# A change to a kernel

A Trainium2 kernel in Tile. Each change is traced through the code before it is run; then its result is given, and at the end why.

## The kernel

This version passes the check below. Parts that the changes do not touch are left out, as marked.

~~~python
# ... lines 1 to 13 stand in the diff
PSUM = bass.MemoryType.PSUM
BEHIND = mybir.DependencyInfo(mybir.DependencyClass.NoSync, mybir.DependencyReason.DATA)
AFTER = mybir.DependencyInfo(mybir.DependencyClass.Sync, mybir.DependencyReason.DATA)
P = 128
H = 16
DH = 8
SLOT = 32
MX = 2 * DH
BG = 4
AG = 2
# ... lines 24 to 37 stand in the diff
    tc: tile.TileContext,
    x: bass.AP,
    ctx_1024: bass.AP,
    g_xattn: bass.AP,
    g_ffn: bass.AP,
    Wqkv: bass.AP,
    bqkv: bass.AP,
    Wqkv_aux: bass.AP,
    bqkv_aux: bass.AP,
    Wo: bass.AP,
    bo: bass.AP,
    g_head: bass.AP,
    gate_w: bass.AP,
    gate_bias: bass.AP,
    We_gate: bass.AP,
    We_up: bass.AP,
    We_down: bass.AP,
    Ws_gate: bass.AP,
    Ws_up: bass.AP,
    Ws_down: bass.AP,
    out: bass.AP,
):
    nc = tc.nc
    B, S, D = x.shape
    NBLK = B // BG
    TB = BG * S
    const = ctx.enter_context(tc.tile_pool(name="const", bufs=1))
    keep = ctx.enter_context(tc.tile_pool(name="keep", bufs=1))
    dram = ctx.enter_context(tc.tile_pool(name="dram", bufs=1, space=bass.MemoryType.DRAM))
    ictx = ExitStack()
    lp = ctx.enter_context(tc.tile_pool(name="lp", bufs=2))
    fix = ctx.enter_context(tc.tile_pool(name="fix", bufs=1))
    work = ctx.enter_context(tc.tile_pool(name="work", bufs=2))
    ps_s = ctx.enter_context(tc.tile_pool(name="ps_s", bufs=3, space=PSUM))
    early = ExitStack()
    ps_m = [early.enter_context(tc.tile_pool(name="ps_m", bufs=2, space=PSUM))]
    ps_y = []
    def bank(name):
        return ps_m[-1].tile([P, 512], F32, tag="m", name=name)
    def banks(name):
        return ps_s.tile([P, 2, 512], F32, tag="s", name=name)
    def share_banks():
        early.close()
        ps_m.append(ctx.enter_context(tc.tile_pool(name="ps_m1", bufs=1, space=PSUM)))
        ps_y.append(ctx.enter_context(tc.tile_pool(name="ps_y", bufs=1, space=PSUM)))
    x_sb = [keep.tile([P, BG, D], F32, name=f"x{bg}") for bg in range(NBLK)]
    ctx_sb_of = {}
    def load_x(a):
        bg, h = divmod(a, BG // AG)
        nc.sync.dma_start(
            out=x_sb[bg][:, ts(h, AG), :],
            in_=x[a * AG : (a + 1) * AG].rearrange("b t d -> t b d"),
        )
    def load_context(a):
        if a * AG < B:
            ctx_sb_of[a] = keep.tile([P, AG, D], F32, tag="ctx", name=f"ctx{a}", bufs=2)
            nc.sync.dma_start(
                out=ctx_sb_of[a], in_=ctx_1024[a * AG : (a + 1) * AG].rearrange("b t d -> t b d")
            )
    init = ictx.enter_context(tc.tile_pool(name="init", bufs=1))
    def load_rows(src, n, name, pool=const):
        t = pool.tile([P, n], F32, name=name)
        nc.sync.dma_start(out=t, in_=src.partition_broadcast(P))
        return t
# ... lines 102 to 109 stand in the diff
        rows = bias[off : off + D].rearrange("(g r e) -> r g e", r=2, e=MX)
# ... lines 111 to 116 stand in the diff
    make_identity(nc, ident)
    warm = banks("warm")
    for n in range(WARM):
        nc.tensor.matmul(warm[:, n % 2, 0:P], ident, ident, start=True, stop=True)
    wpad = const.tile([P, 3, 2, 4, SLOT], F32, name="wpad")
    nc.gpsimd.memset(wpad, 0.0)
    mhalf = const.tile([P, BG], F32, name="mhalf")
    nc.gpsimd.memset(mhalf, -0.5)
    blk = init.tile([P, H, DH], F32, name="blk")
    nc.gpsimd.memset(blk, 1.0)
    for base, step, mult in ((0, -DH, 1), (DH - 1, DH, -1)):
        cleared = nc.gpsimd.affine_select(
            out=blk,
            in_=blk,
            compare_op=ALU.is_ge,
            fill=0.0,
            base=base,
# ... lines 134 to 140 stand in the diff
    nc.vector.tensor_reduce(
        mask, blk[:, :, 0].rearrange("p (g j) -> p j g", j=4), AX.X, ALU.add
    )
    nc.scalar.activation(init.tile([1, 1], F32, name="table"), one, AF.Tanh)
    V = nc.vector
    newest = {}
    def follow(inst, engine):
        if engine in newest:
            tc.add_manual_dep(inst.ins, newest[engine], BEHIND)
        return inst
    def ln_stats(src, mv):
        st = work.tile([P, V.BN_STATS_DIM], F32, tag="bnst", name="bnst", bufs=4)
        V.bn_stats(st, src)
        V.bn_aggr(mv, st)
    def ln_scales(mv, n, name):
        rs = work.tile([P, n], F32, tag=f"rs{n}", name=f"rs_{name}")
        nc.gpsimd.tensor_scalar(rs, mv[:, :, 1], EPS, None, ALU.add)
        k = nc.gpsimd.tensor_tensor(rs, rs, mhalf[:, 0:n], ALU.pow)
        newest["POOL"] = k.ins.name
        return rs
    def normalize(engine, dst, src, mv, rs, i):
        return engine.tensor_scalar(
            dst, src, mv[:, i, 0:1], rs[:, i : i + 1], ALU.subtract, ALU.mult
        )
    for n, (w, off) in enumerate(((wqkv_sb, 0), (wqkv_sb, D), (wqkva_sb, D))):
# ... lines 166 to 174 left out
    def clear_values(n):
        k = follow(nc.gpsimd.memset(vpads[n], 0.0), "POOL")
        tc.add_manual_dep(k.ins, cleared.ins.name, BEHIND)
# ... lines 178 to 181 left out
    def copy_some():
        for qk, bd in copies:
            for r in range(2):
                for j in range(2):
                    if j == 0 and ps_y:
                        nc.scalar.mul(bd[:, r, j, :], qk[:, r], mask[:, j : j + 1])
                    else:
                        nc.gpsimd.tensor_scalar(
                            bd[:, r, j, :], qk[:, r], mask[:, j : j + 1], None, ALU.mult
                        )
        copies.clear()
    parts = {}
    def prepare(a):
        bg, h = divmod(a, BG // AG)
        xs = x_sb[bg][:, ts(h, AG), :]
        ctx_sb = ctx_sb_of.pop(a)
        mv = work.tile([P, AG, 2], F32, tag="mv", name=f"mv{a}")
        for i in range(AG):
            ln_stats(xs[:, i, :], mv[:, i, :])
        rs = ln_scales(mv, AG, f"a{a}")
        yield
        xn = lp.tile([P, AG, D], F32, tag="xn", name=f"xn{a}")
# ... lines 204 to 210 stand in the diff
                nc.tensor.transpose(tp[:, ts((1 - n) * AG + i, P)], src[:, i, :], ident)
        nc.scalar.copy(srcT.rearrange("p k s -> p (k s)"), tp)
        load_context(a + 1)
        if a + 2 < 2 * NBLK:
            load_x(a + 2)
        yield
        qkk = [lp.tile([P, 2, AG * S], F32, tag=f"qk{n}", name=f"qk{a}_{n}") for n in range(3)]
        bds = [lp.tile([P, 2, 2, AG * S], F32, tag=f"bd{n}", name=f"bd{a}_{n}") for n in range(3)]
        vs = vpads[a % 2]
        for n, kind in ((1, 0), (0, 0), (2, 1)):
            pp = bank(f"pp{a}_{n}").rearrange("p (r s) -> p r s", r=2)
            for r in range(2):
                nc.tensor.matmul(
                    pp[:, r],
                    wpad[:, n, r].rearrange("p g e -> p (g e)"),
                    srcT[:, kind],
# ... lines 227 to 229 left out
            if a == 0 and n == 1:
                for k in range(WARM // 2):
                    nc.tensor.matmul(warm[:, k % 2, 0:P], ident, ident, start=True, stop=True)
# ... lines 233 to 240 left out
            else:
                for r in range(2):
                    k = nc.scalar.activation(
# ... lines 244 to 246 left out
                        scale=mask[:, 0:1],
# ... lines 248 to 263 left out
        for kind in range(2):
# ... lines 265 to 289 left out
    gw_sb = init.tile([E, D], F32, name="gw_sb")
# ... lines 291 to 294 left out
    bps = banks("bps")
    for n in range(3):
        for r in range(2):
            nc.tensor.matmul(
                bps[:, 0, n * 2 + r : n * 2 + r + 1],
                bpad[:, n, r].rearrange("p g e -> p (g e)"),
                one,
                start=True,
                stop=True,
            )
    V.tensor_copy(bcol.rearrange("p n r -> p (n r)"), bps[:, 0, 0:6])
    for j in range(2):
        V.tensor_scalar(bcolj[:, j], bcol, mask[:, j : j + 1], None, ALU.mult)
    next(steps)
    clear_values(0)
    next(steps)
# ... lines 311 to 316 stand in the diff
    follow(nc.scalar.activation(tgf, gf, AF.Tanh), "ACT")
    follow(
        V.tensor_scalar(gcoef[:, 1, :], gcoef[:, 1, :], HALF, HALF, ALU.mult, ALU.add), "DVE"
    )
    V.tensor_scalar(gcoef[:, 0, :], gcoef[:, 1, :], -1.0, 1.0, ALU.mult, ALU.add)
    for kind, w in enumerate((wqkv_sb, wqkva_sb)):
        V.tensor_tensor(
            wv_sb[:, kind].rearrange("p (h e) -> p h e", e=DH),
            w[:, 2 * D : 3 * D].rearrange("p (h e) -> p h e", e=DH),
            gcoef[:, kind, :].unsqueeze(2).to_broadcast([P, H, DH]),
            ALU.mult,
        )
# ... lines 329 to 334 stand in the diff
                nc.gpsimd.tensor_tensor(
                    cv[:, kind, r].rearrange("p g (j e) -> p g j e", e=DH),
                    bias.rearrange("p (g r j e) -> p r g j e", r=2, j=2, e=DH)[:, r],
                    gcoef[:, kind, :]
                    .rearrange("p (g r j) -> p r g j", r=2, j=2)[:, r]
                    .unsqueeze(3)
                    .to_broadcast([P, 4, 2, DH]),
                    ALU.mult,
                )
        cvs = init.tile([P, D], F32, name="cvs")
        nc.gpsimd.tensor_tensor(
# ... lines 346 to 348 left out
            ALU.add,
        )
        cps = bank("cps")
        nc.tensor.transpose(cps[:, 0:D], cvs, ident)
        nc.tensor.transpose(cps[:, D : D + E], gw_sb, ident[:E, :E])
        cvT = init.tile([P, D], F32, name="cvT")
        V.tensor_copy(cvT, cps[:, 0:D])
        V.tensor_copy(gwT, cps[:, D : D + E])
        bops = bank("bops")
# ... lines 358 to 363 stand in the diff
    wd_sb = keep.tile([P, NPAIR, D], F32, name="wd_sb")
    wsg_sb = keep.tile([P, F], F32, name="wsg_sb")
    wsu_sb = keep.tile([P, F], F32, name="wsu_sb")
    wsd_sb = keep.tile([F, D], F32, name="wsd_sb")
    def load_experts(e0):
        e1, p0 = e0 + 8, e0 // 2
        yield nc.sync.dma_start(
            out=wg_sb[:, e0:e1, :], in_=We_gate[e0:e1].rearrange("e d f -> d e f")
        )
        yield nc.sync.dma_start(
            out=wu_sb[:, e0:e1, :], in_=We_up[e0:e1].rearrange("e d f -> d e f")
        )
        yield nc.sync.dma_start(
            out=wd_sb[:, p0 : p0 + 4, :],
            in_=We_down[e0:e1].rearrange("(p e) f d -> (e f) p d", e=2),
        )
    def load_shared():
        yield nc.sync.dma_start(out=wsg_sb, in_=Ws_gate)
        yield nc.sync.dma_start(out=wsu_sb, in_=Ws_up)
# ... lines 383 to 389 stand in the diff
        qkk, vs, bds = parts[a]
        return b, kind, i, qkk[0], qkk[1 + kind], vs[:, kind], bds[0], bds[1 + kind]
    nm_of = {}
# ... lines 393 to 399 stand in the diff
                p0 = g * SLOT
                mm = nc.tensor.matmul(
                    sp[g // 2][:, g % 2, 2 * r : 2 * r + 2, :],
                    q[p0 : p0 + SLOT, r, ts(i, S)],
                    kbd[p0 : p0 + SLOT, r, :, ts(i, S)],
                    start=True,
                    stop=True,
                )
        reached[u] = mm.ins.name
        for gp in range(2):
            V.tensor_reduce(
                nm[:, :, 2 * gp : 2 * gp + 2, MX].rearrange("p b g -> p g b"),
                sp[gp],
                AX.X,
# ... lines 414 to 416 left out
        nm_of[u] = nm
    qa_of = {}
    def queries(u):
        b, kind, i, q, k, v, qbd, kbd = unit_parts(u)
        nm = nm_of.pop(u)
# ... lines 422 to 433 left out
    def softmax(u):
        b, kind, i, q, k, v, qbd, kbd = unit_parts(u)
        qa = qa_of.pop(u)
        st = [banks(f"st{u}_{gp}").rearrange("p g (n s) -> p g n s", s=S) for gp in range(2)]
        for r in range(2):
            for g in range(4):
                p0 = g * SLOT
                nc.tensor.matmul(
                    st[g // 2][:, g % 2, 2 * r : 2 * r + 2, :],
                    k[p0 : p0 + SLOT, r, ts(i, S)],
                    qa[p0 : p0 + SLOT, r],
# ... lines 445 to 448 left out
        for gp in range(2):
            pt = work.tile([P, 2, 4, S], F32, tag="pt", name=f"pt{u}_{gp}", bufs=3)
            nc.scalar.activation(pt, st[gp], AF.Exp, scale=1.0 / math.sqrt(DH))
            p_of[u].append(pt)
    osb_of = {}
    def values(u):
        b, kind, i, q, k, v, qbd, kbd = unit_parts(u)
        pt = p_of.pop(u)
        op = bank(f"op{u}").rearrange("p (n s) -> p n s", s=S)
        for r in range(2):
            for j in range(2):
                for g in range(4):
                    nc.tensor.matmul(
                        op[g * SLOT : (g + 1) * SLOT, r],
                        v[:, i, g, 2 * r + j, :],
                        pt[g // 2][:, g % 2, 2 * r + j, :],
                        start=j == 0,
# ... lines 466 to 472 stand in the diff
        ot = bank(f"ot{b}")
        for n in range(4):
            nc.tensor.transpose(ot[:, ts(n, S)], osb[:, n, :], ident)
# ... lines 476 to 482 stand in the diff
            rd.unsqueeze(3).to_broadcast([P, H, 2, DH]),
            ALU.mult,
        )
        return at.rearrange("p n j e -> p (n j e)")
    def mix(b, af):
        mt = bank(f"mt{b}")
        for kind in range(2):
            nc.tensor.matmul(
                mt[:, 0:S], af[:, ts(kind, D)], ident, start=kind == 0, stop=kind == 1
            )
        msb = work.tile([P, S], F32, tag="msb", name=f"msb{b}")
        nc.scalar.copy(msb, mt[:, 0:S])
        return msb
    def project(b, msb):
        bg, i = divmod(b, BG)
        yp = bank(f"yp{b}")
        nc.tensor.matmul(yp[:, 0:D], msb, wo_sb, start=True, stop=True)
# ... lines 500 to 510 stand in the diff
            if i == 1:
                yield False
        yield True
# ... lines 514 to 520 stand in the diff
        lg = bank(f"lg{t}")
        for i in range(BG):
            nc.tensor.matmul(lg[:, ts(i, E)], xt[:, ts(i, P)], gwT, start=True, stop=True)
        s = new([BG, E], "sc")
# ... lines 525 to 533 stand in the diff
        yield False
        v = sb.rearrange("p t (g m) -> p (t g) m", g=NG)
        G = BG * NG
        hi, lo = new([G, 4], "hi4"), new([G, 4], "lo4")
        V.tensor_tensor(hi, v[:, :, 0:4], v[:, :, 4:8], ALU.max)
        V.tensor_tensor(lo, v[:, :, 0:4], v[:, :, 4:8], ALU.min)
        for m in (2, 1):
            h2, l2, mn = new([G, m], f"hi{m}"), new([G, m], f"lo{m}"), new([G, m], f"mn{m}")
# ... lines 542 to 546 left out
            if m == 2:
                yield False
        gs = new([BG, NG], "gs")
        V.tensor_tensor(gs.rearrange("p t g -> p (t g)"), hi[:, :, 0], lo[:, :, 0], ALU.add)
        yield False
        other = gs.unsqueeze(2).to_broadcast([P, BG, NG, NG])
        own = gs.unsqueeze(3).to_broadcast([P, BG, NG, NG])
        gt, eq = new([BG, NG, NG], "gt"), new([BG, NG, NG], "eq")
        V.tensor_tensor(gt, other, own, ALU.is_gt)
        V.tensor_tensor(eq, other, own, ALU.is_equal)
        yield False
        V.tensor_tensor(eq, eq, lower.unsqueeze(1).to_broadcast([P, BG, NG, NG]), ALU.mult)
        V.tensor_tensor(gt, gt, eq, ALU.add)
        yield False
        gm = new([G], "gm")
        V.tensor_reduce(gm, gt.rearrange("p t i j -> p (t i) j"), AX.X, ALU.add)
        V.tensor_scalar(gm, gm, float(TG), None, ALU.is_lt)
        pen = new([G], "pen")
        V.tensor_scalar(pen, gm, BIG, -BIG, ALU.mult, ALU.add)
        yield False
        V.tensor_tensor(v, v, gm.unsqueeze(2).to_broadcast([P, G, E // NG]), ALU.mult)
        V.tensor_tensor(v, v, pen.unsqueeze(2).to_broadcast([P, G, E // NG]), ALU.add)
        yield False
        sel = new([BG, E], "sel")
        for i in range(BG):
            top = rt.tile([P, TOPK], F32, tag="top", name=f"top{t}_{i}", bufs=4)
            V.max(top, sb[:, i, :])
            V.match_replace(sel[:, i, :], top, sb[:, i, :], -3.3e38)
# ... lines 575 to 581 stand in the diff
        V.tensor_reduce(den, tw, AX.X, ALU.add)
        V.tensor_scalar(den, den, 1e-20, None, ALU.add)
# ... lines 584 to 625 stand in the diff
            sums[t] = ps_y[0].tile([P, TB], F32, tag="y", name=f"y{t}")
        nc.tensor.matmul(
            sums[t],
            wd_sb[:, n, :] if n < NPAIR else wsd_sb,
            h if n < NPAIR else h[0:F],
            start=n == NPAIR,
            stop=n == NPAIR - 1,
        )
        if n == NPAIR - 1:
            ysb = hp.tile([P, TB], F32, tag="th", name=f"ysb{t}", bufs=3)
            w = TB // 2 if t == NBLK - 1 else TB
            for k in range(TB // w):
                nc.scalar.activation(
                    ysb[:, ts(k, w)], sums[t][:, ts(k, w)], AF.Identity, scale=tgf
                )
            ended.append((t, ysb, w // P))
    ended = []
    def finish(t, ysb, w):
        yt = bank(f"yt{t}")
        for k in range(BG // w):
            for i in range(k * w, (k + 1) * w):
                nc.tensor.transpose(yt[:, ts(i, P)], ysb[:, ts(i, P)], ident)
            xs = x_sb[t][:, ts(k, w), :]
            V.tensor_tensor(
                xs.rearrange("p t d -> p (t d)"),
                yt[:, ts(k, w * P)],
                xs.rearrange("p t d -> p (t d)"),
                ALU.add,
            )
# ... lines 655 to 669 stand in the diff
    takes_bank = False
    outputs = iter(())
    def route_some(n, free=False):
        nonlocal routed, takes_bank
        for _ in range(n):
            if not routing or takes_bank and not free:
                return
            free = False
            takes_bank = next(routing[0], None)
            if takes_bank is None:
                routing.pop(0)
                routed += 1
                if routed == 1:
                    share_banks()
    def use_bank():
        if ended:
            finish(*ended.pop(0))
        else:
            route_some(1, True)
    def output(b, osb):
        at = divide(b, osb)
        yield
        msb = mix(b, at)
        yield
        project(b, msb)
        if b % BG == BG - 1:
            routing.append(route(b // BG))
    def more(it):
        next(it, None)
    tc_order = ExitStack()
    tc_order.enter_context(
        tc.manual_schedule(
            engines={
                mybir.EngineType.PE,
                mybir.EngineType.Activation,
                mybir.EngineType.DVE,
                mybir.EngineType.Pool,
# ... lines 707 to 713 stand in the diff
        if u % UA == 0 and 0 < u:
            steps = prepare(u // UA + 1) if u < NU - UA else iter(())
        mixed = bool(ps_y)
        if 0 <= u - 1 < NU:
            queries(u - 1)
        if u == 0:
            first, steps = steps, prepare(1)
            more(steps)
            more(steps)
        if u < NU:
            scores_max(u)
        if u == 0:
            finish_gates()
            more(first)
            ictx.close()
# ... lines 729 to 734 stand in the diff
                in_=lower,
                compare_op=ALU.is_gt,
                fill=0.0,
                base=0,
                pattern=[[1, NG], [-1, NG]],
# ... lines 740 to 747 stand in the diff
            more(steps)
            copy_some()
        osb = values(u - 2) if 0 <= u - 2 < NU else None
        if osb is not None:
            outputs = output((u - 2) // 2, osb)
        if 0 <= u - 1 < NU:
            softmax(u - 1)
        if not mixed:
            more(outputs)
            route_some(1)
            if k == 0 < u:
                more(steps)
            if u:
                more(steps)
            copy_some()
            route_some(2)
            if k % 2 == 0:
                use_bank()
            continue
        add_up()
        if k % 2 == 0:
            more(outputs)
        elif k == 1:
            more(steps)
# ... lines 772 to 778 stand in the diff
        elif k == 2:
            more(steps)
        else:
            use_bank()
# ... lines 783 to 789 stand in the diff
        else:
            more(steps)
# ... lines 792 to 811 stand in the diff
    "x",
    "ctx_1024",
    "g_xattn",
    "g_ffn",
    "L0_xattn_Wqkv",
    "L0_xattn_bqkv",
    "L0_xattn_Wqkv_aux",
# ... lines 819 to 832 left out
def kernel(**inputs):
# ... lines 834 to 840 left out
    for name in _INS:
        a = _np.ascontiguousarray(inputs[name])
        arrays[f"in_{name}_dram"] = a
        args.append(
            nc.dram_tensor(
# ... lines 846 to 848 left out
    for i, (shape, dtype) in enumerate(_OUTS):
        dt = _mybir.dt.from_np(_np.dtype(dtype))
        args.append(nc.dram_tensor(f"out_{i}_dram", shape, dt, kind="ExternalOutput").ap())
# ... lines 852 to 856 left out
~~~

## The check

Each version is built for the chip and then run in the instruction-level simulator with its race detector on. The run must end, and the outputs must be finite and agree with the reference within bounds. A version can fail by a data race, a semaphore race, a deadlock, NaN or inf, wrong values, a read of memory that it has not written, or a refusal by the build. The simulator fills memory that was never written with NaN and refuses most reads of bytes that still belong to an earlier tile. Tile gives a tile its slot at its first write; tiles of one tag take their slots in the order in which the code first writes them, while other ready work may be reordered; a deadlock over slots is found when the kernel is built.

## Change 1, to the kernel above

~~~diff
--- before.py
+++ after.py
@@ -1,13 +1,16 @@
 import math
 from contextlib import ExitStack
 from functools import partial
+from itertools import islice
 import concourse.bass as bass
 import concourse.tile as tile
 from concourse import mybir
-from concourse.bass import ts
+from concourse.bass import IndirectOffsetOnAxis, ds, ts
 from concourse.masks import make_identity
 from concourse._compat import with_exitstack
 F32 = mybir.dt.float32
+I32 = mybir.dt.int32
+U32 = mybir.dt.uint32
 AF = mybir.ActivationFunctionType
 ALU = mybir.AluOpType
 AX = mybir.AxisListType
@@ -24,14 +27,23 @@
 E = 64
 F = 64
 NPAIR = E // 2
-PQ = 2
+PQ = 1
+S0 = 1
+ROUNDS = (3, 3)
+DUE = 46
+MORE = 9
 LAG = 2
 WARM = 16
 NG, TG, TOPK = 8, 4, 8
+EG = E // NG
+GP = EG // 2
+ST = 128
+QS = 4
 ROUTE_SCALE = 2.5
 HALF = 0.5
 BIG = 3.0e38
 EPS = 1e-5
+ROUND = 12582912.0
 @with_exitstack
 def gated_block_kernel(
     ctx: ExitStack,
@@ -102,8 +114,8 @@
     bpad = init.tile([1, 3, 2, 4, SLOT], F32, name="bpad")
     nc.vector.memset(bpad, 0.0)
     nc.vector.memset(bpad[:, 1:3, :, :, MX : MX + 1], 1.0)
-    wqkv_sb = const.tile([P, 3 * D], F32, name="wqkv_sb")
-    wqkva_sb = const.tile([P, 3 * D], F32, name="wqkva_sb")
+    wqkv_sb = init.tile([P, 3 * D], F32, name="wqkv_sb")
+    wqkva_sb = init.tile([P, 3 * D], F32, name="wqkva_sb")
     load_x(0)
     nc.scalar.dma_start(out=wqkv_sb, in_=Wqkv)
     for n, (bias, off) in enumerate(((bqkv, 0), (bqkv, D), (bqkv_aux, D))):
@@ -111,6 +123,22 @@
         nc.sync.dma_start(out=bpad[:, n, :, :, 0:MX], in_=rows.unsqueeze(0))
     nc.scalar.dma_start(out=wqkva_sb, in_=Wqkv_aux)
     load_context(0)
+    NW = D + E
+    NT = [-(-(n * TB * TG // ST + NG - 1) // QS) * QS for n in ROUNDS]
+    NQ = [n // QS for n in NT]
+    xslot = [dram.tile([n * ST, NW], F32, tag=f"xs{c}", name=f"xslot{c}") for c, n in enumerate(NT)]
+    yslot = [dram.tile([n * ST, D], F32, tag=f"ys{c}", name=f"yslot{c}") for c, n in enumerate(NT)]
+    S1 = S0 + sum(ROUNDS)
+    between = keep.tile([1, 1], F32, name="between")
+    zero = keep.tile([P, NW], F32, name="zero")
+    nc.gpsimd.memset(zero, 0.0)
+    def clear_slots():
+        for c, n in enumerate(NT):
+            rows = xslot[c].rearrange("(a p r) d -> a p r d", p=P, r=8)
+            for a in range(n * ST // P // 8):
+                yield nc.sync.dma_start(
+                    out=rows[a], in_=zero.unsqueeze(1).to_broadcast([P, 8, NW])
+                )
     one = init.tile([1, 1], F32, name="one")
     nc.vector.memset(one, 1.0)
     ident = const.tile([P, P], F32, name="ident")
@@ -134,7 +162,7 @@
             pattern=[[step, H], [0, DH]],
             channel_multiplier=mult,
         )
-    nmpads = [fix.tile([P, 4, 4, SLOT], F32, name=f"nm{n}") for n in range(3)]
+    nmpads = [fix.tile([P, 4, 4, SLOT], F32, name=f"nm{n}") for n in range(2)]
     for t in nmpads:
         nc.vector.memset(t, 0.0)
     mask = const.tile([P, 4], F32, name="mask")
@@ -204,7 +232,7 @@
         for i in range(AG):
             normalize(nc.gpsimd if a else V, xn[:, i, :], xs[:, i, :], mv, rs, i)
         yield
-        srcT = lp.tile([P, 2, AG * S], F32, tag="srcT", name=f"srcT{a}")
+        srcT = lp.tile([P, 2, AG * S], F32, tag="srcT", name=f"srcT{a}", bufs=1)
         tp = bank(f"tp{a}")
         for n, src in enumerate((ctx_sb, xn)):
             for i in range(AG):
@@ -311,6 +339,7 @@
     next(steps)
     tgx = const.tile([P, 1], F32, name="tgx")
     tgf = const.tile([P, 1], F32, name="tgf")
+    tgf2 = const.tile([P, 1], F32, name="tgf2")
     gcoef = init.tile([P, 2, H], F32, name="gcoef")
     follow(nc.scalar.activation(gcoef[:, 1, :], gh, AF.Tanh, scale=HALF), "ACT")
     follow(nc.scalar.activation(tgx, gx, AF.Tanh), "ACT")
@@ -329,6 +358,7 @@
     next(steps)
     def finish_gates():
         V.tensor_scalar(wo_sb, wo_sb, tgx, None, ALU.mult)
+        V.tensor_scalar(tgf2, tgf, 2.0, None, ALU.mult)
         cv = init.tile([P, 2, 2, 4, MX], F32, name="cv")
         for kind, bias in enumerate((bv_bc, bva_bc)):
             for r in range(2):
@@ -358,6 +388,40 @@
         nc.tensor.matmul(bops[:, 0:D], cvT, wo_sb, start=True, stop=True)
         V.scalar_tensor_tensor(tgbo, bo_bc, tgx, bops[:, 0:D], ALU.mult, ALU.add)
     gwT = const.tile([P, E], F32, name="gwT")
+    ones = const.tile([P, P], F32, name="ones")
+    before = const.tile([P, P], F32, name="before")
+    number = const.tile([P, NG], F32, name="number")
+    tcol = const.tile([P, 1], F32, name="tcol")
+    def count_tables():
+        nc.gpsimd.memset(ones, 1.0)
+        nc.gpsimd.affine_select(
+            out=before,
+            in_=ones,
+            compare_op=ALU.is_gt,
+            fill=0.0,
+            base=0,
+            pattern=[[1, P]],
+            channel_multiplier=-1,
+        )
+        nc.gpsimd.iota(
+            number, [[1, NG]], base=0, channel_multiplier=0, allow_small_or_imprecise_dtypes=True
+        )
+        nc.gpsimd.iota(
+            tcol, [[P, 1]], base=0, channel_multiplier=1, allow_small_or_imprecise_dtypes=True
+        )
+        for c in range(len(ROUNDS)):
+            for k in state[c]:
+                nc.gpsimd.memset(state[c][k], 0.0)
+    place, table, state = [], [], []
+    for c, n in enumerate(ROUNDS):
+        place.append(keep.tile([P, n * BG, TG], U32, name=f"place{c}"))
+        table.append(keep.tile([1, P], I32, name=f"table{c}"))
+        state.append(
+            {
+                k: keep.tile([P, w], F32, tag=f"st_{k}{c}", name=f"{k}{c}")
+                for k, w in (("cnt", NG), ("tiles", NG), ("off", NG), ("used", 1), ("owner", NG))
+            }
+        )
     lower = const.tile([P, NG, NG], F32, name="lower")
     wg_sb = keep.tile([P, E, F], F32, name="wg_sb")
     wu_sb = keep.tile([P, E, F], F32, name="wu_sb")
@@ -383,7 +447,10 @@
         yield nc.sync.dma_start(out=wsd_sb, in_=Ws_down)
     weight_loads = [partial(load_experts, e0) for e0 in range(0, E, 8)] + [load_shared]
     mv2 = [keep.tile([P, BG, 2], F32, tag=f"mv2_{i}", name=f"mv2_{i}") for i in range(NBLK)]
-    w_dram = [dram.tile([E, TB], F32, tag=f"wd{t}", name=f"w_dram{t}") for t in range(NBLK)]
+    w_dram = {
+        t: dram.tile([E, TB], F32, tag=f"wd{t}", name=f"w_dram{t}")
+        for t in (*range(S0), *range(S1, NBLK))
+    }
     def unit_parts(u):
         b, kind = divmod(u, 2)
         a, i = divmod(b, AG)
@@ -393,7 +460,7 @@
     reached = {}
     def scores_max(u):
         b, kind, i, q, k, v, qbd, kbd = unit_parts(u)
-        nm = nmpads[u % 3]
+        nm = nmpads[u % 2]
         sp = [banks(f"sp{u}_{gp}").rearrange("p g (n s) -> p g n s", s=S) for gp in range(2)]
         for r in range(2):
             for g in range(4):
@@ -466,7 +533,7 @@
                         stop=j == 1,
                     )
         if kind == 0:
-            osb_of[b] = work.tile([P, 4, S], F32, tag="osb", name=f"osb{b}")
+            osb_of[b] = work.tile([P, 4, S], F32, tag="osb", name=f"osb{b}", bufs=1)
         nc.scalar.copy(osb_of[b][:, 2 * kind : 2 * kind + 2, :], op[:, 0:2])
         return osb_of.pop(b) if kind else None
     def divide(b, osb):
@@ -476,7 +543,7 @@
         oh = ot.rearrange("p (n e) -> p n e", e=SLOT)
         rd = work.tile([P, H, 2], F32, tag="rd", name=f"rd{b}")
         V.reciprocal(rd, oh[:, :, MX : MX + 2])
-        at = work.tile([P, H, 2, DH], F32, tag="at", name=f"at{b}")
+        at = work.tile([P, H, 2, DH], F32, tag="at", name=f"at{b}", bufs=1)
         V.tensor_tensor(
             at,
             oh[:, :, 0:MX].rearrange("p n (j e) -> p n j e", e=DH),
@@ -500,11 +567,19 @@
         V.tensor_tensor(x_sb[bg][:, i, :], yp[:, 0:D], x_sb[bg][:, i, :], ALU.add)
         ln_stats(x_sb[bg][:, i, :], mv2[bg][:, i, :])
     xT = {}
+    scatters = [[] for _ in ROUNDS]
+    to_scatter = []
+    def scatter_some(n):
+        for _ in range(min(n, len(to_scatter))):
+            f, *a = to_scatter.pop(0)
+            f(*a)
     def route(t):
         def new(shape, tag):
             return rt.tile([P, *shape], F32, tag=tag, name=f"{tag}_{t}")
         rs = ln_scales(mv2[t], BG, f"r{t}")
-        xn = new([BG, D], "xn2")
+        sparse = S0 <= t < S1
+        row = rt.tile([P, BG, NW], F32, tag="row", name=f"row{t}", bufs=2)
+        xn = row[:, :, 0:D]
         yield False
         for i in range(BG):
             normalize(nc.gpsimd, xn[:, i, :], x_sb[t][:, i, :], mv2[t], rs, i)
@@ -514,7 +589,7 @@
         tp = bank(f"xtp{t}")
         for i in range(BG):
             nc.tensor.transpose(tp[:, ts(i, P)], xn[:, i, :], ident)
-        xt = rt.tile([P, TB], F32, tag="xT", name=f"xT{t}", bufs=2)
+        xt = rt.tile([P, TB], F32, tag="xTs" if sparse else "xT", name=f"xT{t}")
         xT[t] = xt
         nc.scalar.copy(xt, tp)
         yield True
@@ -525,9 +600,19 @@
         sf = s.rearrange("p t e -> p (t e)")
         nc.scalar.activation(sf, lg[:, 0 : BG * E], AF.Exp, scale=-1.0)
         yield False
+        if sparse:
+            h = hidden(t, NPAIR)
+            yield False
         V.tensor_scalar(sf, sf, 1.0, None, ALU.add)
         V.reciprocal(s[:, 0:2], s[:, 0:2])
-        yield False
+        yield sparse
+        if sparse:
+            y = bank(f"sh{t}")
+            for i in range(BG):
+                nc.tensor.matmul(y[:, ts(i, D)], h[0:F, ts(i, P)], wsd_sb, start=True, stop=True)
+            xs = x_sb[t].rearrange("p t d -> p (t d)")
+            V.scalar_tensor_tensor(xs, y, tgf, xs, ALU.mult, ALU.add)
+            yield False
         V.reciprocal(s[:, 2:4], s[:, 2:4])
         sb = new([BG, E], "sb")
         V.tensor_tensor(sb, s, gb_bc.unsqueeze(1).to_broadcast([P, BG, E]), ALU.add)
@@ -575,7 +660,7 @@
             if i % 2:
                 yield False
         V.tensor_tensor(sel, sel, sb, ALU.not_equal)
-        tw = new([BG, E], "tw")
+        tw = row[:, :, D:NW]
         V.tensor_tensor(tw, sel, s, ALU.mult)
         yield False
         den = new([BG], "den")
@@ -584,42 +669,267 @@
         V.reciprocal(den, den)
         yield False
         V.tensor_tensor(tw, tw, den.unsqueeze(2).to_broadcast([P, BG, E]), ALU.mult)
-        V.tensor_scalar(tw, tw, HALF * ROUTE_SCALE, None, ALU.mult)
+        V.tensor_scalar(tw, tw, ROUTE_SCALE * (HALF if t < S1 else 1.0), None, ALU.mult)
+        if sparse:
+            yield from find_places(t, gm, row, new)
+            return
         yield True
         wp = bank(f"wp{t}")
         for i in range(BG):
             nc.tensor.transpose(wp[0:E, ts(i, P)], tw[:, i, :], ident)
-        wT = rt.tile([E, TB], F32, tag="wT", name=f"wT{t}")
-        nc.scalar.copy(wT, wp[0:E, :])
-        nc.sync.dma_start(out=w_dram[t], in_=wT)
-        load_weights(t, 0)
+        wT = rt.tile([P, TB], F32, tag="wT", name=f"wT{t}")
+        nc.scalar.copy(wT[0:E], wp[0:E, :])
+        nc.sync.dma_start(out=w_dram[t], in_=wT[0:E])
+    def find_places(t, gm, row, new):
+        c = 0
+        while t - S0 >= sum(ROUNDS[: c + 1]):
+            c += 1
+        t0 = S0 + sum(ROUNDS[:c])
+        st = state[c]
+        sel = gm.rearrange("p (t g) -> p t g", g=NG)
+        pf = new([BG, NG], "pf")
+        V.tensor_copy(pf[:, 0], sel[:, 0])
+        for i in range(1, BG):
+            V.tensor_tensor(pf[:, i], pf[:, i - 1], sel[:, i], ALU.add)
+        yield True
+        pp = bank(f"pos{t}")[:, 0 : (BG + 1) * NG].rearrange("p (t e) -> p t e", e=NG)
+        nc.tensor.matmul(pp[:, 0:BG], before, sel, start=True, stop=False)
+        nc.tensor.matmul(pp[:, 1:BG], ones, pf[:, 0 : BG - 1], start=False, stop=True)
+        nc.tensor.matmul(pp[:, BG], ones, pf[:, BG - 1], start=True, stop=True)
+        yield False
+        pos = new([BG + 1, NG], "pos")
+        V.tensor_copy(pos, pp)
+        nxt, up, more = new([NG], "nxt"), new([NG], "up"), new([NG], "more")
+        V.tensor_tensor(nxt, pos[:, BG], st["cnt"], ALU.add)
+        V.tensor_scalar(up, nxt, 1.0 / ST, 0.5 - 0.5 / ST, ALU.mult, ALU.add)
+        V.tensor_scalar(up, up, ROUND, None, ALU.add)
+        V.tensor_scalar(up, up, ROUND, None, ALU.subtract)
+        V.tensor_tensor(more, up, st["tiles"], ALU.subtract)
+        end, base = new([NG], "end"), new([NG], "base")
+        V.tensor_tensor_scan(end, ones[:, 0:NG], more, st["used"], ALU.mult, ALU.add)
+        V.tensor_tensor(base, end, more, ALU.subtract)
+        yield False
+        offn, thr, shift, diff = (new([NG], k) for k in ("offn", "thr", "shift", "diff"))
+        V.tensor_tensor(offn, base, st["tiles"], ALU.subtract)
+        V.tensor_scalar(offn, offn, float(ST), None, ALU.mult)
+        V.scalar_tensor_tensor(thr, st["tiles"], float(ST), st["cnt"], ALU.mult, ALU.subtract)
+        V.tensor_tensor(shift, st["cnt"], offn, ALU.add)
+        V.tensor_tensor(diff, st["off"], offn, ALU.subtract)
+        yield False
+        def every(a):
+            return a.unsqueeze(1).to_broadcast([P, BG, NG])
+        key, low = new([BG, NG], "key"), new([BG, NG], "low")
+        V.tensor_tensor(low, pos[:, 0:BG], every(thr), ALU.is_lt)
+        V.tensor_tensor(key, pos[:, 0:BG], every(shift), ALU.add)
+        V.tensor_tensor(low, low, every(diff), ALU.mult)
+        V.tensor_tensor(key, key, low, ALU.add)
+        V.scalar_tensor_tensor(key, key, 1.0, sel, ALU.add, ALU.mult)
+        yield False
+        tops = new([BG, TOPK], "tops")
+        for i in range(BG):
+            V.max(tops[:, i, :], key[:, i, :])
+        i0 = (t - t0) * BG
+        V.tensor_scalar(place[c][:, i0 : i0 + BG, :], tops[:, :, 0:TG], -1.0, None, ALU.add)
+        def scatter(i, r):
+            nc.gpsimd.memset(between, 0.0)
+            k = nc.gpsimd.indirect_dma_start(
+                out=xslot[c],
+                out_offset=IndirectOffsetOnAxis(ap=place[c][:, i0 + i, r : r + 1], axis=0),
+                in_=row[:, i, :],
+                in_offset=None,
+            ).ins
+            tc.declare_no_dep(k, group=f"scatter{c}", reason="a place holds one token")
+            tc.add_to_no_dep_group(f"scatter{c}", k)
+            scatters[c].append(k.name)
+        yield False
+        to_scatter.extend((scatter, i, r) for i in range(BG) for r in range(TG))
+        V.scalar_tensor_tensor(diff, more, 0.0, diff, ALU.is_gt, ALU.mult)
+        V.tensor_tensor(st["off"], st["off"], diff, ALU.subtract)
+        V.tensor_copy(st["cnt"], nxt)
+        V.tensor_copy(st["tiles"], up)
+        V.tensor_copy(st["used"], end[:, NG - 1 : NG])
+        own = st["owner"]
+        V.scalar_tensor_tensor(own, base, tcol, own, ALU.is_le, ALU.add)
+        V.scalar_tensor_tensor(own, end, tcol, own, ALU.is_gt, ALU.add)
+        if t + 1 < t0 + ROUNDS[c]:
+            return
+        owner, oc = new([NG], "ownr"), new([1], "oc")
+        V.scalar_tensor_tensor(owner, own, float(ROUNDS[c]), number, ALU.subtract, ALU.mult)
+        V.tensor_reduce(oc, owner, AX.X, ALU.add)
+        yield True
+        orow = bank(f"orow{c}")
+        nc.tensor.matmul(orow[0:1, 0:P], oc, ident, start=True, stop=True)
+        V.tensor_copy(table[c], orow[0:1, 0:P])
     cws = {}
     def load_weights(t, n):
-        cw = hp.tile([P, PQ, TB], F32, tag="cw", name=f"cw{t}_{n}", bufs=3)
-        rows = w_dram[t].rearrange("(n p e) t -> n e p t", p=PQ, e=2)
+        cw = hp.tile([P, TB], F32, tag="cw", name=f"cw{t}_{n}", bufs=3)
         for e in range(2):
             nc.sync.dma_start(
-                out=cw[e * F : (e + 1) * F], in_=rows[n, e].partition_broadcast(F)
+                out=cw[e * F : (e + 1) * F], in_=w_dram[t][2 * n + e].partition_broadcast(F)
             )
         cws[t, n] = cw
+    def shaped(h, gate):
+        return h if len(gate.shape) == 2 else h.rearrange("p (e f) -> p e f", e=EG)
+    def silu_times(name, m, gu, gate, alone, h):
+        th = hp.tile([P, TB], F32, tag="th", name=f"th{name}", bufs=3)
+        if alone:
+            nc.scalar.activation(th[0:m], gu[0:m, 0], AF.Silu)
+        else:
+            nc.scalar.activation(th[0:m], gu[0:m, 0], AF.Tanh, scale=HALF)
+            V.scalar_tensor_tensor(th[0:m], th[0:m], 1.0, gu[0:m, 0], ALU.add, ALU.mult)
+        V.tensor_tensor(th[0:m], gu[0:m, 1], th[0:m], ALU.mult)
+        if gate is None:
+            nc.gpsimd.tensor_scalar(h[0:m], th[0:m], 1.0 if alone else HALF, None, ALU.mult)
+        elif alone:
+            V.tensor_tensor(shaped(h, gate), shaped(th, gate), gate, ALU.mult)
+        else:
+            nc.gpsimd.tensor_tensor(shaped(h, gate), shaped(th, gate), gate, ALU.mult)
+        return h
     def hidden(t, n):
         m = P if n < NPAIR else F
-        if n % PQ == 0 and n < NPAIR and (n // PQ + 1) * PQ < NPAIR:
-            load_weights(t, n // PQ + 1)
+        if n == NPAIR and not S0 <= t < S1:
+            for k in range(2):
+                load_weights(t, k)
+        elif n + 2 < NPAIR:
+            load_weights(t, n + 2)
         gu = banks(f"gu{t}_{n}")
         for i, (wr, ws) in enumerate(((wg_sb, wsg_sb), (wu_sb, wsu_sb))):
             lhsT = wr[:, 2 * n : 2 * n + 2, :].rearrange("p e f -> p (e f)") if n < NPAIR else ws
             nc.tensor.matmul(gu[0:m, i], lhsT, xT[t], start=True, stop=True)
-        th = hp.tile([P, TB], F32, tag="th", name=f"th{t}_{n}", bufs=3)
-        nc.scalar.activation(th[0:m], gu[0:m, 0], AF.Tanh, scale=HALF)
-        V.scalar_tensor_tensor(th[0:m], th[0:m], 1.0, gu[0:m, 0], ALU.add, ALU.mult)
-        V.tensor_tensor(th[0:m], gu[0:m, 1], th[0:m], ALU.mult)
-        h = hp.tile([P, TB], F32, tag="h", name=f"h{t}_{n}", bufs=LAG + 1)
-        if n < NPAIR:
-            nc.gpsimd.tensor_tensor(h, th, cws[t, n // PQ][:, n % PQ, :], ALU.mult)
+        gate = cws.pop((t, n)) if n < NPAIR else None
+        if S0 <= t < S1:
+            h = rt.tile([P, TB], F32, tag="wT", name=f"hs{t}")
         else:
-            nc.gpsimd.tensor_scalar(h[0:m], th[0:m], HALF, None, ALU.mult)
-        return h
+            h = hp.tile([P, TB], F32, tag="h", name=f"h{t}_{n}", bufs=LAG + 1)
+        return silu_times(f"{t}_{n}", m, gu, gate, alone, h)
+    rows_of, parts_of = {}, {}
+    def load_rows_of(c, q):
+        if q >= NQ[c]:
+            return
+        xq = rt.tile([P, QS, NW], F32, tag="xq", name=f"xq{c}_{q}")
+        k = nc.sync.dma_start(
+            out=xq,
+            in_=xslot[c][q * QS * P : (q + 1) * QS * P].rearrange("(a p) d -> p a d", p=P),
+        ).ins
+        for name in scatters[c]:
+            tc.add_manual_dep(k, name, AFTER)
+        rows_of[c, q] = xq
+    def begin_tiles(c, q):
+        xq = rows_of.pop((c, q))
+        v = [
+            nc.tensor.value_load(
+                table[c][0:1, q * QS + a : q * QS + a + 1], min_val=0, max_val=NG - 1
+            )
+            for a in range(QS)
+        ]
+        tp = banks(f"xq{c}_{q}t")
+        for a in range(QS):
+            nc.tensor.transpose(tp[:, 0, ts(a, P)], xq[:, a, 0:D], ident)
+        for a in range(QS):
+            w = xq[:, a, D:NW].rearrange("p (g e) -> p g e", e=EG)
+            nc.tensor.matmul(
+                tp[:, 1, ts(a, EG)],
+                ident,
+                w[:, ds(v[a], 1), :].rearrange("p o e -> p (o e)"),
+                start=True,
+                stop=True,
+            )
+        xt = rt.tile([P, QS * P], F32, tag="xqT", name=f"xqT{c}_{q}", bufs=2)
+        nc.scalar.copy(xt, tp[:, 0])
+        wq = rt.tile([P, QS, EG], F32, tag="wq", name=f"wq{c}_{q}", bufs=2)
+        nc.scalar.copy(wq.rearrange("p a e -> p (a e)"), tp[:, 1, 0 : QS * EG])
+        parts_of[c, q] = [xt, wq, v, None]
+    def group_hidden(c, q, n):
+        if n == 0:
+            parts_of[c, q][3] = alone
+        xt, wq, v, later = parts_of[c, q]
+        gu = banks(f"gu{c}_{q}_{n}")
+        for i, w in enumerate((wg_sb, wu_sb)):
+            w = w.rearrange("p (g e) f -> p g (e f)", g=NG)
+            nc.tensor.matmul(
+                gu[:, i],
+                xt[:, ts(n, P)],
+                w[:, ds(v[n], 1), :].rearrange("p o f -> p (o f)"),
+                start=True,
+                stop=True,
+            )
+        h = hp.tile([P, TB], F32, tag="h", name=f"h{c}_{q}_{n}", bufs=LAG + 1)
+        gate = wq[:, n, :].unsqueeze(2).to_broadcast([P, EG, F])
+        return silu_times(f"{c}_{q}_{n}", P, gu, gate, later, h)
+    def group_turn(c, q, n, h):
+        ht = banks(f"ht{c}_{q}_{n}")
+        for p in range(GP):
+            nc.tensor.transpose(ht[:, 0, ts(p, P)], h[:, ts(p, P)], ident)
+        hs = rt.tile([P, GP * P], F32, tag="hT", name=f"hT{c}_{q}_{n}", bufs=2)
+        nc.scalar.copy(hs, ht[:, 0])
+        return hs
+    def group_down(c, q, n, hs):
+        if n == 0:
+            sums[c, q] = ps_y[0].tile([P, TB], F32, tag="y", name=f"y{c}_{q}")
+        xt, wq, v, later = parts_of[c, q]
+        w = wd_sb.rearrange("p (g n) d -> p g n d", g=NG)
+        for p in range(GP):
+            nc.tensor.matmul(
+                sums[c, q][:, ts(n, D)],
+                hs[:, ts(p, P)],
+                w[:, ds(v[n], 1), p, :].rearrange("p o d -> p (o d)"),
+                start=p == 0,
+                stop=p == GP - 1,
+            )
+        if n < QS - 1:
+            return
+        yo = hp.tile([P, QS * D], F32, tag="th", name=f"yo{c}_{q}", bufs=3)
+        nc.scalar.activation(yo, sums[c, q], AF.Identity, scale=tgf2 if later else tgf)
+        nc.sync.dma_start(
+            out=yslot[c][q * QS * P : (q + 1) * QS * P].rearrange("(a p) d -> p a d", p=P),
+            in_=yo.rearrange("p (a d) -> p a d", a=QS),
+        )
+        del parts_of[c, q]
+        if q == NQ[c] - 1:
+            to_gather.extend([None] * 6 + list(gathers(c)))
+    to_gather = []
+    def gather_some(n):
+        while to_gather and n:
+            n -= 1
+            f = to_gather.pop(0)
+            while f and not f():
+                f = to_gather.pop(0) if to_gather else None
+    def gathers(c):
+        t0 = S0 + sum(ROUNDS[:c])
+        def gather(k, n, r):
+            if n == r == 0:
+                k["yg"] = work.tile([P, 2, TG, D], F32, tag="pt", name=f"yg{c}_{k['i']}", bufs=3)
+            nc.gpsimd.indirect_dma_start(
+                out=k["yg"][:, n, r, :],
+                out_offset=None,
+                in_=yslot[c],
+                in_offset=IndirectOffsetOnAxis(
+                    ap=place[c][:, 2 * k["i"] + n, r : r + 1], axis=0
+                ),
+            )
+            return True
+        def add(k):
+            yg = k["yg"]
+            V.tensor_tensor(yg[:, :, 0:2], yg[:, :, 0:2], yg[:, :, 2:4], ALU.add)
+            V.tensor_tensor(yg[:, :, 0], yg[:, :, 0], yg[:, :, 1], ALU.add)
+            t, i = divmod(t0 * BG + 2 * k["i"], BG)
+            xs = x_sb[t][:, i : i + 2, :]
+            V.tensor_tensor(xs, yg[:, :, 0], xs, ALU.add)
+            b0 = t * BG + i
+            nc.sync.dma_start(out=out[b0 : b0 + 2].rearrange("b t d -> t b d"), in_=xs)
+            return False
+        last = None
+        for i in range(ROUNDS[c] * BG // 2):
+            k = {"i": i}
+            for n in range(2):
+                for r in range(TG):
+                    yield partial(gather, k, n, r)
+                if n == 0 and last:
+                    yield partial(add, last)
+            last = k
+        yield lambda: True
+        yield lambda: True
+        yield partial(add, last)
     sums = {}
     def down(t, n, h):
         if n == NPAIR:
@@ -655,15 +965,54 @@
             b0 = t * BG + k * w
             nc.sync.dma_start(out=out[b0 : b0 + w].rearrange("b t d -> t b d"), in_=xs)
     waiting = []
-    todo = [(t, n) for t in range(NBLK) for n in (NPAIR, *range(NPAIR))]
+    todo = [("all", t, n) for t in range(S0) for n in (NPAIR, *range(NPAIR))]
+    for c in range(len(ROUNDS)):
+        for q in range(NQ[c]):
+            for n in range(GP):
+                todo.append(("part", c, q, n))
+    todo += [("all", t, n) for t in range(S1, NBLK) for n in (NPAIR, *range(NPAIR))]
     routed = 0
+    alone = False
+    clock = 0
+    begun = {}
+    def round_begins():
+        nonlocal clock
+        clock += 1
+        for c in range(len(ROUNDS)):
+            if routed < S0 + sum(ROUNDS[: c + 1]) or to_scatter and c not in begun:
+                continue
+            at = clock - begun.setdefault(c, clock)
+            if at == 1:
+                load_rows_of(c, 0)
+            elif at == 4:
+                begin_tiles(c, 0)
+                load_rows_of(c, 1)
+    def ready(job):
+        if job[0] == "all":
+            return job[1] < routed
+        return job[1] in begun and clock - begun[job[1]] >= 7
     def pair():
-        if todo and todo[0][0] < routed:
-            t, n = todo.pop(0)
-            waiting.append((t, n, hidden(t, n)))
+        if todo and ready(todo[0]):
+            kind, *job = todo.pop(0)
+            if kind == "all":
+                waiting.append((job, hidden(*job)))
+            else:
+                waiting.append((job, group_hidden(*job)))
+                c, q, n = job
+                if n == 0 and q + 1 < NQ[c]:
+                    begin_tiles(c, q + 1)
+                    load_rows_of(c, q + 2)
+    turned = []
     def add_up(lag=LAG):
+        if turned:
+            job, hs = turned.pop()
+            group_down(*job, hs)
         if len(waiting) > lag:
-            down(*waiting.pop(0))
+            job, h = waiting.pop(0)
+            if len(job) == 2:
+                down(*job, h)
+            else:
+                turned.append((job, group_turn(*job, h)))
     NU = 2 * B
     UA = 2 * AG
     routing = []
@@ -707,7 +1056,30 @@
             }
         )
     )
+    clear = clear_slots()
+    credit = 0.0
+    def plan(u):
+        nonlocal credit
+        if not todo or not ready(todo[0]):
+            return ()
+        if todo[0][0] == "all":
+            left, due = sum(j[:2] == todo[0][:2] for j in todo), DUE
+        else:
+            left, due = sum(j[:2] == todo[0][:2] for j in todo), NU + MORE
+        credit += min(4.0, left / max(1, due - u))
+        n = int(credit)
+        credit -= n
+        return ((), (1,), (0, 2), (0, 1, 2), (0, 1, 2, 3))[n]
+    def some_pair(there):
+        if there:
+            pair()
+        scatter_some(1)
+        round_begins()
+        gather_some(1)
     for u in range(NU + 5):
+        if 10 <= u:
+            for k in islice(clear, 1):
+                tc.add_manual_dep(k.ins, reached[min(u, NU) - 1], AFTER)
         if 1 <= u <= len(weight_loads):
             for k in weight_loads[u - 1]():
                 tc.add_manual_dep(k.ins, reached[u - 1], AFTER)
@@ -729,6 +1101,7 @@
             rt = ctx.enter_context(tc.tile_pool(name="rt", bufs=1))
             hp = ctx.enter_context(tc.tile_pool(name="hp", bufs=2))
             clear_values(1)
+            count_tables()
             nc.gpsimd.memset(lower, 1.0)
             nc.gpsimd.affine_select(
                 out=lower,
@@ -740,8 +1113,9 @@
                 channel_multiplier=0,
             )
         k = u % UA
+        turns = plan(u) if mixed else ()
         if mixed:
-            pair()
+            some_pair(0 in turns)
         elif k % 2 == 0:
             more(outputs)
         else:
@@ -772,7 +1146,7 @@
         else:
             use_bank()
         route_some(2)
-        pair()
+        some_pair(1 in turns)
         add_up()
         if k % 2:
             more(outputs)
@@ -783,7 +1157,7 @@
         if k == 0:
             more(steps)
         route_some(1)
-        pair()
+        some_pair(2 in turns)
         add_up()
         if k % 2 == 0:
             more(outputs)
@@ -792,20 +1166,24 @@
         if k == 0:
             more(steps)
         route_some(1)
-        pair()
+        some_pair(3 in turns)
         if k == 3:
             more(steps)
         elif k % 2 == 0:
             use_bank()
         copy_some()
         add_up()
+    alone = True
     while todo:
-        pair()
+        some_pair(True)
         add_up()
         use_bank()
-        route_some(1)
+        route_some(2)
+        if todo and todo[0][0] == "all":
+            gather_some(1)
     while waiting:
         add_up(0)
+    gather_some(len(to_gather))
     finish(*ended.pop())
     tc_order.close()
 _INS = [
~~~

### Trace

1. Diff in order.
 - Constants: PQ 1, S0=1, ROUNDS=(3,3), DUE, MORE, EG=8, GP=4, ST=128, QS=4.
 - `wqkv_sb` and `wqkva_sb` move to pool `init`.
 - DRAM `xslot`/`yslot` and SBUF `zero` are new, as is `clear_slots`.
 - `nmpads` goes 3 to 2; `srcT`, `osb` and `at` go to bufs=1.
 - `tgf2`, `count_tables`, `place`, `table` and `state` are new.
 - `route` gets `row`, tags `xTs`/`wT`, the shared expert for blocks 1..6, and `find_places`.
 - `load_weights` is per pair; `silu_times` is split out.
 - Group functions use tags `xq`, `xqT`, `wq`, `h`, `hT`, `y`, `th`. Gathers use tag `pt`.
 - The todo list, the clock, `plan` and the tail are reworked.

2. Sizes. TB=512 if S=128. NT = ceil((3*512*4/128+7)/4)*4 = ceil(55/4)*4 = 56, and NQ=14. `xslot` has 7168 rows; `(a p r)` with 1024 rows per a gives 7 clears, matching `n * ST // P // 8` = 7. Fourteen clears run from u=10 to 23, round 0 at 10..16. Is any clear traced after a scatter? Block 1 ends with b=7, whose values come at u=17, so its scatters are later than u=17. Block 4 ends at b=19, u=41. All clears come first, and the no-dep group holds scatters only. Unused rows are zero rather than NaN.

3. Single buffers. `nmpads[u % 2]`: `queries(u - 1)` stands before `scores_max(u)`, so the one tile read is the other one. `osb`: the kind-1 half is written at odd u, and `more(outputs)` runs `divide` in that u, before the next kind-0 write. `at` is read by `mix` at the next even u, before the next `divide`. `srcT` is the third segment of `prepare`; at u=0 `prepare(1)` takes only two segments before `more(first)`. The readers of `srcT` are partly left out, but a closed order is visible. Printed uses of `wqkv_sb` (`wpad` and `wv_sb` building) precede `ictx.close()`.

4. Places. `before` has 1 where column > partition, an exclusive prefix; `ones` times `pf` adds the earlier token blocks. The third matmul's start clears bits but not data, as the Trainium skill's PSUM page states, and columns 0..BG-1 need no further accumulation. `up`: nxt=128 gives 1.496, rounded to 1; nxt=129 gives 1.504, rounded to 2; 0 gives 0. `thr` = 128*tiles-cnt separates the open tile (old `off`) from new ones (`offn`). `off` is replaced only where `more` > 0. With `more`=0, base equals end, so the owner increment is exactly 1; subtracting 3 leaves 1 only for the owner. An unowned tile gets group 0 and zero rows. Each `gm` row has four ones, so the top 8 keys begin with four positive ones. Indices lie in 0..7167 and never repeat within a round, so a scatter has no duplicate rows.

5. Scales. In the loop, tanh gives twice silu and weights carry HALF for t < 7. With `alone`, Silu gives one silu and `tgf2` restores the factor. `parts_of[c, q][3]` is fixed at n=0, so a quad does not mix the two. Block 7 omits HALF and runs only in the tail. Shared: HALF or 1.0 accordingly.

6. Group math. `gu[:, i]` is tokens by (e f) at 512 columns, one bank. Four transposes give (e f) by token; `wd_sb` viewed `(g n)` supplies matching pairs. `sums` columns `ts(n, D)`: each start clears bits after the previous chain has stopped. PSUM: 3*2+1+1 = 8 banks. VectorE operations take one PSUM input each. Pool reads `th`, `wq` and `cw`, all SBUF.

7. `xq` has one slot and `xqT` and `wq` two. Does `begin_tiles(1,0)` come before round 0 is finished? If so, ACT could wait for a slot whose reader comes later in the trace, and that could be a deadlock. With NU=64 (B=32, as S1=7 and DUE=46 suggest; the shapes are left out), round 0 is due at 73 while the loop ends at u=68. Block 3 is routed about u=44, its scatters take 4 more u, and block 0's jobs end near 46. So about 56*4/23, 10 jobs, remain for the tail.

8. Round 1's start. Block 6's last output runs `project` late in u=58 (k=2). The route has 27 segments, with bank segments allowed only at `use_bank` (k=3 early, k=0 middle and end, k=2 end). Segments run, once block 5's route ends early in u=60: u=60: 1–4; 62: 5; 63: 6,7; 64: 8–11; 65: 12–15; 66: 16–20; 67: 21–25; 68: 26,27. Segment 26 extends `to_scatter` by 16 early in u=68. Three scatters go in u=68, so 13 remain. `routed < S0 + ... or to_scatter and c not in begun` therefore holds round 1 until tail pass 13. The load is at pass 14 and `begin_tiles(1, 0)` at pass 17. Round 0's 10 jobs end by pass 10. Suspicion closed, with a margin of a few passes.

9. Scatter lifetime. `row` has two slots; row t+2 is claimed about 16 u after row t, while scatters take 4 u. Row 7 needs row 5, whose scatters come near u=59..64. The load adds AFTER edges to every name in `scatters[c]`, complete because `to_scatter` is empty when the round begins.

10. Gathers. `yslot[c]` is written wholly by quads 0..13 before `to_gather` is extended, in the tail, when no `softmax` takes tag `pt` any more. The two shapes are both 1024 floats. `yg` is summed after its eight gathers are traced. `last` adds every pair, and the end drains the list. `h` has 3 slots and `waiting` stays at 2 after each `add_up`; `turned` is emptied at the next `add_up`, before block 7 ends.

11. `cw`: pairs 0 and 1 are loaded at NPAIR, then n+2, so at most three live; `cws.pop` finds each. `w_dram[7]` is written before `routed` reaches 8, and `ready` tests that. `xT[7]` reuses the slot of `xT[0]` after block 0's jobs are over.

12. Space. Freed per partition: cw 6 KiB, wqkv 3, nm 2, srcT 2, osb 2, at 1, about 16. Added: row 3 (net of `xn2` and `tw`), xq 3, xqT 4, hT 4, xTs 2, small tables 4, about 20. The total cannot be formed.

13. Forecast. No fault is met. The riskiest new access is round 1's `xq`/`xqT` slot; the `to_scatter` test in `round_begins` keeps it behind round 0. Remaining doubt lies in space, and in the race detector's treatment of the declared scatter group. A pass is expected.

Verdict before the run: it passes the check (chance of passing: 73 in 100).

### Result

The version deadlocked.

~~~text
DeadlockException: Deadlock detected!
Tile ctx10_3528 (needed by I-3529, InstDMACopy from kernel.py::106) is waiting for a slot of tag 'ctx' of pool 'keep' (bufs=2); all of that tag's slots are held by ctx8_2611, ctx9_3079.
Tile nt26_2747 (needed by I-2748, InstMatmult from kernel.py::491) is waiting for a slot of tag 'm' of pool 'ps_m1' (bufs=1); all of that tag's slots are held by pos1_2739.
Tile cw0_13_2951 (needed by I-2952, InstDMACopy from kernel.py::767) is waiting for a slot of tag 'cw' of pool 'hp' (bufs=3); all of that tag's slots are held by cw0_10_2621, cw0_11_2715, cw0_12_2828.
If the tiles on a line above must be live at the same time, raise bufs= for their tag or give some of them another tag.
  line 1230, in kernel: with _tile.TileContext(nc) as tc:
~~~

## Trying a fix

The second line decides: `nt26` waits for the only slot of tag `m` in `ps_m1`, held by `pos1`. In `find_places` the matmuls into `pos{t}` are followed by `yield False`, and `V.tensor_copy(pos, pp)` stands only in the next segment. At u=26 (k=2) the closing `use_bank` can trace those matmuls; u=27 reaches `queries(26)`, likely the owner of `nt26`, before any `route_some`. TensorE then waits for the copy, which stands in VectorE's kept order behind the reductions of `scores_max(27)`, and their matmuls stand behind `nt26`. The `ctx` and `cw` lines fit as followers of that stop. The change added this yield. The bank must be read out in the segment that fills it, so the yield goes behind the copy. The added `sh` and `orow` banks already do so.

~~~diff
--- before.py
+++ after.py
@@ -697,7 +697,7 @@
         nc.tensor.matmul(pp[:, 1:BG], ones, pf[:, 0 : BG - 1], start=False, stop=True)
         nc.tensor.matmul(pp[:, BG], ones, pf[:, BG - 1], start=True, stop=True)
-        yield False
         pos = new([BG + 1, NG], "pos")
         V.tensor_copy(pos, pp)
+        yield False
         nxt, up, more = new([NG], "nxt"), new([NG], "up"), new([NG], "more")
         V.tensor_tensor(nxt, pos[:, BG], st["cnt"], ALU.add)
~~~

Every printed bank taken by `route` is now read out before its segment ends, so a later `nt` tile waits only for a copy traced before it. The number of segments and all tile sizes stay the same, so the round timing and the space do not move. What remains is a fault the early stop hid: the slots of `xq` and `xqT` in the tail, the scatter group under the race detector, or a wrong value. A pass is more likely than not. Chance of passing: 73 in 100.

The patched version passed the check.

The pass confirms that reading `pos1` out in the segment that fills it ends the deadlock, and that the `ctx` and `cw` waits needed no repair of their own. It does not confirm the exact u, nor that `queries(26)` owns `nt26`, a reading of left-out lines marked likely. The patch cures the fault for the check, and the patched version was not run on a chip. It gives up only the chance to trace other work between the matmuls and the copy. The printed code shows no other place to mend.

## Why change 1 failed

The rule comes from the message and the code: under a kept engine order, the last reader of a tile must not stand behind work that needs a later tile waiting for the same slot. For a one-slot tag it is enough that the last reader is traced before the next claim of the tag. `yield False` only says that the next segment takes no bank; it does not keep `ot`, `mt`, `yp` or `op` from claiming one meanwhile. Before the change, the banks of `route` (`xtp`, `lg`, `wp`) were each read in the segment that filled them.

On a chip. The build stops while the instructions are being ordered, so no program exists and nothing reaches a chip.

The trace in hindsight. Step 4 is right in what it computes but incomplete. It checked the arithmetic of `pp` but never asked where that tile's last reader stands. Step 6 counted "3*2+1+1 = 8 banks" and so had the one-slot figure, yet closed on capacity alone. Step 8 walked the segments of `route` and did not check that a bank opened in one segment is read in that segment. Step 13's "No fault is met" and its expected pass are therefore false. Step 12 also counts `xTs` as added without the 2 KiB freed when `xT` went from two slots to one, but the failure does not turn on that.

The printed code showed it: `share_banks` opens `ps_m1` with `bufs=1` after the first route, and a yield parts the `pos` matmuls from their copy.

The deadlock hunt in step 7 looked only at `xq`, `xqT` and `wq`. The patched version passed with those lines unchanged, so they held no deadlock in this build.

To carry over. When a change leaves a tile unread across a `yield` under a fixed engine order, look at what may be traced there. If what is traced there needs more tiles of the same tag live at the same time than there are free slots, the tile's last reader must not stand in its engine's order behind work that needs the waiting tile. Tracing the last reader before the `yield` is the simple way to make sure of this.
